# A change to a kernel

A Trainium2 kernel in Tile for eight cores. Each change is traced through the code before it is run; then its result is given, and at the end why.

## The inputs

From the reference program:

~~~python
kernel_name = 'mk_adaln_ffn_d1_seqx_r2_286705'
~~~

The reference program's inputs, by name, type and shape, before any split over the cores:

~~~text
x: bfloat16 [2, 2048, 512]
cond_1024: bfloat16 [2, 512]
L0_cond_Wx: bfloat16 [512, 512]
L0_cond_Wh: bfloat16 [512, 512]
L0_cond_b: bfloat16 [512]
L0_ffn_w1: bfloat16 [2048, 512]
L0_ffn_b1: bfloat16 [2048]
L0_ffn_w2: bfloat16 [512, 2048]
L0_ffn_b2: bfloat16 [512]
~~~

## The kernel

This version passes the check below.

~~~python
import ml_dtypes
import numpy as np
from contextlib import ExitStack
import concourse.bass as bass
import concourse.tile as tile
from concourse import libnrt, mybir
from concourse.replica_groups import get_dma_mask_from_physical
F32 = mybir.dt.float32
F16 = mybir.dt.float16
BF16 = mybir.dt.bfloat16
ALU = mybir.AluOpType
ACTF = mybir.ActivationFunctionType
AX = mybir.AxisListType
ENG = mybir.EngineType
W = 18
L = 8
S = W + L
TOWN = 256
C = TOWN // L
CC = C + 1
HC = -(-S // L)
NT = C + HC
NR = 2 * NT
PITCH = CC + 1
GROUP = [list(range(8))]
MAGIC = 12582912.0
TOL = 2.0 ** -8
def input_shard_spec():
    cores = ("core_a", "core_b", "hbm")
    return {"L0_ffn_w1": (cores, None), "L0_ffn_w2": (cores, None)}
def rank_tables():
    t = np.zeros((8, NR, 2 * NR + 24), np.float32)
    for r in range(8):
        halo = float(r > 0)
        for b in range(2):
            for c in range(C):
                t[r, b * C + c, b * NT + HC + c] = 1.0
            for c in range(HC):
                t[r, 2 * C + b * HC + c, b * NT + c] = halo
            t[r, 0, NR + b * NT:NR + b * NT + HC] = halo
            t[r, 0, NR + b * NT + HC:NR + (b + 1) * NT] = 1.0
        for i in range(24):
            t[r, i, 2 * NR + i] = 1.0 if i >= 8 else float(r == 0)
    return t.astype(ml_dtypes.bfloat16)
def to_first(arm):
    rank = arm.logical % 8
    phys = lambda n: libnrt.logical_to_physical_core_id(n, arm.node_id_4)
    first = phys(arm.logical - rank)
    masks = [get_dma_mask_from_physical(phys(arm.logical - rank + r), first) for r in range(8)]
    return rank, libnrt.PhysicalAddress.from_phys(first, node_id=arm.node_id_4), masks
def kernel(tc, ins, outs):
    nc = tc.nc
    x, cond = ins["x"], ins["cond_1024"]
    Wx, Wh, rb = ins["L0_cond_Wx"], ins["L0_cond_Wh"], ins["L0_cond_b"]
    w1, b1, w2, b2 = ins["L0_ffn_w1"], ins["L0_ffn_b1"], ins["L0_ffn_w2"], ins["L0_ffn_b2"]
    out = outs[0]
    es = ExitStack()
    with es:
        P = es.enter_context(tc.sbuf_pool(name="main", bufs=1))
        rn = ExitStack()
        R = rn.enter_context(tc.sbuf_pool(name="rnn", bufs=1, reuse_waits="tile"))
        hp = rn.enter_context(tc.sbuf_pool(name="hist", bufs=3, reuse_waits="tile"))
        pp = rn.enter_context(tc.psum_pool(name="ring", bufs=1))
        pop = pp.tile([128, 512], F32, name="pop")
        ring = [[None] * 3, [None] * 3]
        for i in (1, 0, 2):
            for b in range(2):
                ring[b][i] = pp.tile([128, 512], F32, name=f"ps{b}{i}")
        tpp = pp.tile([128, 512], F32, name="tpp")
        order_kept = ExitStack()
        order_kept.enter_context(tc.manual_schedule())
        tab_d = nc.inline_tensor(rank_tables(), name="rank_tables")
        eye_d = nc.inline_tensor(np.eye(128, dtype=np.float32), name="eye_f32")
        swap_d = nc.inline_tensor(np.roll(np.eye(128), 64, axis=0).astype(ml_dtypes.bfloat16), name="swap_bf16")
        J0 = (-S) % L
        xo = [R.tile([NR, J0, 512], BF16, name="xo0"), R.tile([NR, L - J0, 512], BF16, name="xo1")]
        tab = R.tile([NR, 2 * NR + 24], BF16, name="tab")
        wxs = R.tile([128, 4, 512], BF16, name="wxs")
        whs = R.tile([128, 4, 512], BF16, name="whs")
        small = R.tile([24, 128], BF16, name="small")
        zero = P.tile([128, 512], BF16, name="zero")
        nc.vector.memset(zero[:], 0.0)
        eye = P.tile([128, 128], F32, name="eye")
        eye255 = P.tile([128, 128], F32, name="eye255")
        biasT = R.tile([128, 4 * NR], F32, name="biasT")
        rbz = R.tile([128, 512], BF16, name="rbz")
        nc.gpsimd.memset(rbz[:], 0.0)
        maskz = R.tile([128, NR], BF16, name="maskz")
        nc.gpsimd.memset(maskz[:], 0.0)
        nc.scalar.dma_start(out=wxs[:], in_=Wx[:, :].rearrange("(k p) h -> p k h", p=128))
        apid = nc.scalar.partition_id()
        nc.scalar.dma_start(out=tab[:], in_=tab_d[bass.ds(apid, 1), :, :].rearrange("o p f -> (o p) f"))
        nc.gpsimd.dma_start(out=rbz[0:1, :], in_=rb[:].unsqueeze(0))
        nc.gpsimd.dma_start(out=small[0:8, :], in_=cond[:, :].rearrange("b (k p) -> (b k) p", p=128))
        nc.gpsimd.dma_start(out=small[8:24, :], in_=b1[:].rearrange("(m p) -> m p", p=128))
        pid = nc.sync.partition_id()
        xv = x[:, :, :].rearrange("b (c j) d -> b c (j d)", j=L)
        hoff = nc.s_assert_within(pid * C - HC * (pid > 0), 0, 7 * C)
        def load_x(part, lo, hi):
            for p0, n, off in ((0, C, pid * C), (2 * C, HC, hoff)):
                nc.sync.dma_start(out=xo[part][p0:p0 + 2 * n, :, :].rearrange("p j d -> p (j d)"),
                                  in_=xv[:, bass.ds(off, n), lo * 512:hi * 512])
        load_x(1, J0, L)
        load_x(0, 0, J0)
        nc.scalar.dma_start(out=whs[:], in_=Wh[:, :].rearrange("(k p) h -> p k h", p=128))
        act0 = R.tile([128, 1], F32, name="act0")
        nc.scalar.activation(act0[:], zero[:, 0:1], ACTF.Tanh)
        w1s = R.tile([128, 2, 512], BF16, name="w1s")
        nc.sync.dma_start(out=w1s[:], in_=w1[:, :].rearrange("(h p) d -> p h d", p=128))
        w2s = P.tile([128, 1024], BF16, name="w2s")
        for h in range(2):
            nc.sync.dma_start(out=w2s[h * 64:(h + 1) * 64, :], in_=w2[:, h * 1024:(h + 1) * 1024])
        nc.sync.dma_start(out=eye[:], in_=eye_d[:, :])
        swap = P.tile([128, 128], BF16, name="swap")
        nc.sync.dma_start(out=swap[:], in_=swap_d[:, :])
        b2s = P.tile([128, 512], BF16, name="b2s")
        nc.sync.dma_start(out=b2s[:], in_=b2[:].unsqueeze(0).broadcast_to([128, 512]))
        xr = P.tile([128, 4, 512], BF16, name="xr")
        for b in range(2):
            nc.sync.dma_start(out=xr[:, 2 * b:2 * b + 2, :], in_=x[b, bass.ds(pid * TOWN, TOWN), :].rearrange(
                "(g p) d -> p g d", p=128))
        xT = [R.tile([128, 4, NR], BF16, name=f"xT{i}") for i in range(3)]
        xw = R.tile([128, L, 4, 2, NT], F32, name="xw")
        h0c = R.tile([128, 4, NR], BF16, name="h0c")
        b1T = P.tile([128, 16], F32, name="b1T")
        hfin = P.tile([128, L, 2, 4, PITCH], F16, name="hfin")
        hwarm = P.tile([128, 2, 4, PITCH], F16, name="hwarm")
        eyeh = P.tile([128, 128], F16, name="eyeh")
        eyeb = P.tile([128, 128], BF16, name="eyeb")
        nc.gpsimd.memset(h0c[:], 0.0)
        pieces = [(g, lo, lo + 256) for g in range(4) for lo in (0, 256)]
        gath = [P.tile([128, 8, hi - lo], BF16, name=f"gath{g}{lo}") for g, lo, hi in pieces]
        for b in range(2):
            for i in range(3):
                for rep in range(1 + (i < 2) + (b > i)):
                    nc.tensor.matmul(ring[b][i][:], lhsT=zero[:, 0:128], rhs=zero[:], start=True, stop=True,
                                     skip_group_check=True)
        order = [(s - S) % L for s in range(L)]
        tbank = lambda i: {1: ring[0][0], 2: ring[0][1]}.get(i, tpp)
        pbank = lambda i: {0: ring[1][1], 1: ring[1][0]}.get(i, pop)
        def turn(i):
            t = tbank(i)
            xs = xo[0][:, order[i], :] if order[i] < J0 else xo[1][:, order[i] - J0, :]
            for k in range(4):
                nc.tensor.matmul(t[:, k * NR:(k + 1) * NR], lhsT=xs[:, k * 128:(k + 1) * 128],
                                 rhs=tab[:, 0:NR], start=True, stop=True, skip_group_check=True)
            v = t[:, 0:4 * NR].rearrange("p (k t) -> p k t", k=4)
            if i == 0:
                nc.vector.tensor_copy(xT[i % 3][:], v)
            else:
                nc.scalar.copy(xT[i % 3][:], v)
        def project(i):
            j = order[i]
            t = pbank(i)
            for m in range(4):
                o = t[:, m * NR:(m + 1) * NR]
                ms = slice(m * 128, (m + 1) * 128)
                for k in range(4):
                    nc.tensor.matmul(o, lhsT=wxs[:, k, ms], rhs=xT[i % 3][:, k, :], start=(k == 0), stop=(k == 3 and j > 0),
                                     skip_group_check=True)
                if j == 0:
                    for k in range(4):
                        nc.tensor.matmul(o, lhsT=whs[:, k, ms], rhs=h0c[:, k, :], start=False, stop=(k == 3),
                                         skip_group_check=True)
            nc.vector.tensor_tensor(xw[:, j].rearrange("p m b t -> p (m b t)"), t[:, 0:4 * NR], biasT[:], ALU.add)
        def xslice(s, b, half):
            t = s - S
            j = t % L
            off = (t - j) // L + HC
            return xw[:, j, 2 * half:2 * half + 2, b, off:off + CC]
        def bank(s, b, half):
            return ring[b][(2 * s + half) % 3][:, 0:2 * CC].rearrange("p (m c) -> p m c", m=2)
        def prefill(s, b, half):
            nc.vector.tensor_copy(bank(s, b, half), xslice(s, b, half))
        def state(s, b):
            if s >= W:
                return hfin[:, s - W, b]
            if s == W - 1:
                return hwarm[:, b]
            return states[s, b][:]
        states = {}
        def step(s, b):
            if s < W - 1:
                states[s, b] = hp.tile([128, 4, PITCH], F16, name=f"h{b}")
            new = state(s, b)
            if s == 0:
                for half in range(2):
                    nc.scalar.activation(new[:, 2 * half:2 * half + 2, 1:], xslice(0, b, half), ACTF.Tanh)
            else:
                old = state(s - 1, b)
                for half in range(2):
                    for k2 in range(2):
                        for mm in range(2):
                            m = 2 * half + mm
                            for k in (2 * k2, 2 * k2 + 1):
                                nc.tensor.matmul(bank(s, b, half)[:, mm, :], lhsT=whs[:, k, m * 128:(m + 1) * 128],
                                                 rhs=old[:, k, 1:], start=False, stop=(k == 3), skip_group_check=True)
                    nc.scalar.activation(new[:, 2 * half:2 * half + 2, 1:], bank(s, b, half), ACTF.Tanh)
            if 0 < s < S - 1:
                prefill(s + 1, b, 0)
                prefill(s + 1, b, 1)
        msg1 = P.tile([128, 1], F16, name="msg1")
        m1 = P.tile([128, 1], F32, name="m1")
        s1 = P.tile([128, 1], F32, name="s1")
        i1 = P.tile([128, 1], F32, name="i1")
        red1 = P.tile([128, 1], F16, name="red1")
        q1a = P.tile([128, L, 2, 4, C], F16, name="q1a")
        q1 = P.tile([128, L, 2, 4, C], BF16, name="q1")
        shared = {}
        sc1 = P.tile([128, 16], F32, name="sc1")
        bq1 = P.tile([128, 16], F32, name="bq1")
        r1 = P.tile([128, 16], F32, name="r1")
        def first_scales(st):
            sw1 = wall1[:, :, 1024:1028].bitcast(F32)
            nc.vector.tensor_scalar(sc1[:].rearrange("p (r h) -> p r h", r=8), sw1, st[:], None, ALU.mult)
            yield
            nc.vector.reciprocal(r1[:], sc1[:])
            yield
            nc.vector.tensor_tensor(bq1[:], b1T[:], r1[:], ALU.mult)
            yield
            nc.vector.tensor_scalar(bq1[:], bq1[:], MAGIC, MAGIC, ALU.add, ALU.subtract)
            yield
            nc.vector.tensor_tensor(bq1[:], bq1[:], sc1[:], ALU.mult)
            yield
        def early_max():
            nc.vector.tensor_reduce(msg1[:], hfin[:, 0, 0, :, 2:], AX.XY, ALU.max)
            shared["g1"] = global_max(msg1[:], 1, "g1", 0.0, F16)
        def early_reduce():
            nc.vector.tensor_reduce(red1[:], shared["g1"][:], AX.X, ALU.max)
        def early_spread():
            nc.tensor.matmul(pop[:, 0:128], lhsT=red1[:].broadcast_to([128, 128]), rhs=eyeh[:], start=True, stop=True,
                             skip_group_check=True)
        def early_scale():
            nc.vector.tensor_reduce(m1[:], pop[:, 0:128], AX.X, ALU.max)
        def early_step():
            nc.vector.tensor_scalar(s1[:], m1[:], 1e-8, 1.0 / 255.0, ALU.max, ALU.mult)
        def early_inverse():
            nc.vector.reciprocal(i1[:], s1[:])
        def q_first(eng, lo, hi, b0=0, b1=2):
            eng.tensor_scalar(q1a[:, lo:hi, b0:b1].rearrange("p j b k c -> p (j b k) c"),
                              hfin[:, lo:hi, b0:b1, :, 2:].rearrange("p j b k c -> p (j b k) c"), i1[:], 1024.0,
                              ALU.mult, ALU.add)
        def q_second(lo, hi):
            nc.vector.tensor_scalar(q1[:, lo:hi].rearrange("p j b k c -> p (j b k c)"),
                                    q1a[:, lo:hi].rearrange("p j b k c -> p (j b k c)"), 1024.0, 1024.0, ALU.max,
                                    ALU.subtract)
        msgw1 = R.tile([128, 1024 + 4], BF16, name="msgw1")
        msgw2 = P.tile([128, 1024 + 256], BF16, name="msgw2")
        wall1 = P.tile([128, 8, 1024 + 4], BF16, name="wall1")
        wall2 = P.tile([128, 8, 1024 + 256], BF16, name="wall2")
        am = P.tile([128, 4], F32, name="am")
        amb = P.tile([128, 1], BF16, name="amb")
        w2row = P.tile([128, 128], F32, name="w2row")
        w2sw = msgw2[:, 1024:1280].bitcast(F32)
        m1536 = P.tile([128, 1], F32, name="m1536")
        nc.gpsimd.memset(m1536[:], -1536.0)
        c1024 = P.tile([128, 1], F32, name="c1024")
        nc.gpsimd.memset(c1024[:], 1024.0)
        inv = P.tile([128, 4], F32, name="inv")
        sw = P.tile([128, 4], F32, name="sw")
        w1q = R.tile([128, 2, 512], F16, name="w1q")
        w2q = P.tile([128, 1024], F16, name="w2q")
        pm = P.tile([128, 8], F32, name="pm")
        def piece_max(i, src):
            nc.vector.tensor_reduce(pm[:, i:i + 1], src, AX.X, ALU.max, apply_absolute_value=True)
        def row_scale(lo, hi, n):
            nc.vector.tensor_scalar(sw[0:n, lo:hi], am[0:n, lo:hi], 1e-8, 1.0 / 127.0, ALU.max, ALU.mult)
            nc.vector.reciprocal(inv[0:n, lo:hi], sw[0:n, lo:hi])
        def w1_max(i):
            piece_max(i, w1s[:, i // 2, (i % 2) * 256:(i % 2) * 256 + 256])
        def w1_turn(hh):
            t = tpp[:].bitcast(F16).rearrange("p (k f) -> p k f", k=4)
            for k in range(4):
                nc.tensor.transpose(t[:, k, hh * 128:(hh + 1) * 128], w1q[:, hh, k * 128:(k + 1) * 128], eyeh[:])
        def w1_out(hh, k):
            c = k * 256 + hh * 128
            nc.vector.tensor_scalar(msgw1[:, c:c + 128], tpp[:].bitcast(F16)[:, c:c + 128], 1536.0, None, ALU.subtract)
        def gather(dst, src, stream):
            with tc.collective(replica_groups=GROUP, shared_outs=[dst], sems=1, stream=stream) as cc:
                inc = cc.remote_dma_broadcast_einops(dst, src, remote_sem=cc.sems[0], repeat="R p f -> S p R f")
                cc.wait_inc(cc.sems[0], inc, acquire=[dst])
        def w1_send():
            nc.vector.tensor_copy(msgw1[:, 1024:1028].bitcast(F32), sw[:, 0:2])
            gather(wall1[:], msgw1[:], "w1")
        def global_max(msgt, n, name, floor, dtype=F32):
            allm = P.tile([128, 8 * n + n], dtype, name=f"allm{name}")
            nc.gpsimd.memset(allm[:, 8 * n:], floor)
            gather(allm[:, 0:8 * n].rearrange("p (r n) -> p r n", r=8), msgt, name)
            return allm
        def w2_max(i):
            piece_max(4 + i, w2s[:, i * 256:(i + 1) * 256])
        def w2_combine():
            nc.vector.tensor_reduce(amb[:], pm[:, 4:8], AX.X, ALU.max)
        def w2_spread():
            nc.tensor.matmul(pop[:, 0:128], lhsT=amb[:].broadcast_to([128, 128]), rhs=eyeb[:], start=True, stop=True,
                             skip_group_check=True)
            nc.tensor.matmul(pop[:, 128:129], lhsT=swap[:], rhs=amb[:], start=True, stop=True, skip_group_check=True)
        def w2_row():
            nc.vector.tensor_copy(w2row[:], pop[:, 0:128])
            nc.vector.tensor_tensor(am[:, 2:3], pop[:, 128:129], amb[:], ALU.max)
        def w2_step():
            nc.vector.tensor_tensor(w2row[:, 0:64], w2row[:, 0:64], w2row[:, 64:128], ALU.max)
            nc.vector.tensor_scalar(sw[:, 2:3], am[:, 2:3], 1e-8, 1.0 / 127.0, ALU.max, ALU.mult)
        def w2_inverse():
            nc.vector.reciprocal(inv[:, 2:3], sw[:, 2:3])
            nc.vector.tensor_scalar(w2sw[:, 0:64], w2row[:, 0:64], 1e-8, 1.0 / 127.0, ALU.max, ALU.mult)
        def w2_inverses(i):
            nc.vector.reciprocal(w2sw[:, 64 + 16 * i:80 + 16 * i], w2sw[:, 16 * i:16 * i + 16])
        def w2_quant():
            for q in range(2):
                nc.gpsimd.tensor_scalar(w2q[:, q * 512:(q + 1) * 512], w2s[:, q * 512:(q + 1) * 512], inv[:, 2:3], 1536.0,
                                        ALU.mult, ALU.add)
        def w2_turn():
            t = tpp[:].bitcast(F16)
            for f in range(8):
                nc.tensor.transpose(t[:, f * 128:(f + 1) * 128], w2q[:, f * 128:(f + 1) * 128], eyeh[:])
        def w2_out(q):
            nc.scalar.activation(msgw2[:, q * 512:(q + 1) * 512], tpp[:].bitcast(F16)[:, q * 512:(q + 1) * 512],
                                 ACTF.Identity, bias=m1536[:])
        def w1_max_all():
            nc.vector.tensor_reduce(am[:, 0:2], pm[:, 0:4].rearrange("p (h i) -> p h i", h=2), AX.X, ALU.max)
            nc.vector.tensor_scalar(sw[:, 0:2], am[:, 0:2], 1e-8, 1.0 / 127.0, ALU.max, ALU.mult)
        def w1_quant():
            nc.vector.reciprocal(inv[:, 0:2], sw[:, 0:2])
            for hh in range(2):
                nc.gpsimd.tensor_scalar(w1q[:, hh, :], w1s[:, hh, :], inv[:, hh:hh + 1], 1536.0, ALU.mult, ALU.add)
        w1_outs = [lambda hh=hh, k=k: w1_out(hh, k) for hh in range(2) for k in range(4)]
        middle = {7: [w1_outs[0]], 8: [w1_outs[2]], 9: [w1_outs[4]], 10: [w1_outs[6]], 12: [w2_spread], 13: [w2_step],
                  S - 5: [early_reduce], S - 4: [early_spread], S - 3: [early_step]}
        extra = {
            1: [lambda: w1_max(0), lambda: w1_max(1), lambda: nc.gpsimd.tensor_copy(eyeh[:], eye[:]),
                lambda: nc.gpsimd.tensor_copy(eyeb[:], eye[:]),
                lambda: nc.gpsimd.tensor_scalar(eye255[:], eye[:], 1.0 / 255.0, None, ALU.mult)],
            2: [lambda: w1_max(2), lambda: w1_max(3)],
            3: [w1_max_all, lambda: w2_max(0)],
            4: [w1_quant, lambda: w2_max(1)],
            5: [lambda: w2_max(2), lambda: w2_max(3)],
            6: [lambda: w1_turn(0)],
            7: [lambda: w1_turn(1), w1_outs[1]],
            8: [w1_outs[3]],
            9: [w1_outs[5]],
            10: [w1_outs[7], w1_send],
            11: [w2_combine],
            12: [w2_row],
            13: [w2_inverse],
            14: [lambda: w2_inverses(0)],
            15: [lambda: w2_inverses(1)],
            16: [lambda: w2_inverses(2)],
            17: [lambda: w2_inverses(3)],
            W: [w2_quant],
            S - 4: [early_scale],
            S - 3: [early_inverse, lambda: q_first(nc.gpsimd, 2, 4)],
            S - 2: [lambda: q_first(nc.vector, 0, 2), lambda: q_second(0, 2)],
        }
        nc.vector.tensor_copy(maskz[0:1, :], tab[0:1, NR:2 * NR])
        notfirst = P.tile([1, 1], F32, name="notfirst")
        nc.gpsimd.tensor_copy(notfirst[:], tab[0:1, NR:NR + 1])
        turn(0)
        for m in range(4):
            nc.tensor.matmul(pop[:, m * NR:(m + 1) * NR], lhsT=rbz[:, m * 128:(m + 1) * 128], rhs=maskz[:], start=True,
                             stop=True, skip_group_check=True)
        nc.scalar.copy(biasT[:], pop[:, 0:4 * NR])
        turn(1)
        project(0)
        project(1)
        for b in range(2):
            for half in range(2):
                prefill(1, b, half)
        nc.tensor.matmul(pop[:, 0:24], lhsT=small[:], rhs=tab[0:24, 2 * NR:2 * NR + 24], start=True, stop=True)
        nc.vector.tensor_copy(h0c[:].rearrange("p k (b t) -> p k b t", b=2)[:, :, :, HC],
                              pop[:, 0:8].rearrange("p (b k) -> p k b", b=2))
        nc.vector.tensor_copy(b1T[:], pop[:, 8:24])
        turn(2)
        for s in range(S):
            step(s, 0)
            if s + 3 < L:
                turn(s + 3)
            if s + 2 < L:
                project(s + 2)
            if s == W:
                early_max()
            for f in middle.get(s, []):
                f()
            step(s, 1)
            for f in extra.get(s, []):
                f()
        w2_turn()
        w2_out(0)
        w2_out(1)
        fscale = first_scales(s1)
        q_first(nc.vector, 4, 6)
        next(fscale)
        q_second(2, 4)
        next(fscale)
        q_second(4, 6)
        next(fscale)
        q_first(nc.vector, 6, 7)
        q_first(nc.vector, 7, 8, 0, 1)
        q_first(nc.vector, 7, 8, 1, 2)
        next(fscale)
        q_second(6, 8)
        next(fscale)
        rn.close()
        ffn = ExitStack()
        fp = ffn.enter_context(tc.psum_pool(name="ffn", bufs=6, reuse_waits="tile"))
        gp = ffn.enter_context(tc.psum_pool(name="gmx", bufs=1, reuse_waits="tile"))
        F = ffn.enter_context(tc.sbuf_pool(name="ffns", bufs=1, reuse_waits="tile"))
        wp = ffn.enter_context(tc.sbuf_pool(name="work", bufs=2, reuse_waits="tile"))
        warm = gp.tile([128, 512], F32, name="warm")
        def keep_warm(n):
            for i in range(n):
                nc.tensor.matmul(warm[:], lhsT=zero[:, 0:128], rhs=zero[:], start=True, stop=True,
                                 skip_group_check=True)
        def scales(col, name, tp):
            st = P.tile([128, 1], F32, name=f"s{name}")
            iv = P.tile([128, 1], F32, name=f"i{name}")
            nc.tensor.matmul(tp[:], lhsT=col.broadcast_to([128, 128]), rhs=eye255[:], start=True, stop=True)
            nc.vector.tensor_reduce(st[:], tp[:], AX.X, ALU.max)
            nc.vector.reciprocal(iv[:], st[:])
            return st, iv
        lall = P.tile([128, 1], F32, name="lall")
        msg2 = P.tile([128, 4], F32, name="msg2")
        dmax = P.tile([128, 1], F32, name="dmax")
        lmax = P.tile([128, 4], F32, name="lmax")
        dv = F.tile([128, 8, C], F32, name="dv")
        def late_max(i):
            nc.vector.tensor_reduce(lmax[:, i:i + 1], hfin[:, 2 * i:2 * i + 2, :, :, 2:].rearrange(
                "p j b m c -> p (j b m) c"), AX.XY, ALU.max)
        def misfit():
            nc.vector.tensor_reduce(dmax[:], dv[:].rearrange("p g c -> p (g c)"), AX.X, ALU.max,
                                    apply_absolute_value=True)
            nc.vector.tensor_reduce(lall[:], lmax[:], AX.X, ALU.max)
            nc.vector.tensor_scalar(lall[:], lall[:], m1[:], 2.0, ALU.is_gt, ALU.mult)
            nc.vector.tensor_scalar(msg2[:, 3:4], dmax[:], 1.0 / TOL, lall[:], ALU.mult, ALU.max)
        h1 = F.tile([128, 16, 512], F32, name="h1")
        vmax = P.tile([128, 17], F32, name="vmax")
        def mm1(pf, fb, k, lo=0, hi=512):
            r, hh = fb // 2, fb % 2
            nc.tensor.matmul(pf[:, lo:hi], lhsT=wall1[:, r, k * 256 + hh * 128:k * 256 + hh * 128 + 128],
                             rhs=q1[:, lo // 64:hi // 64, :, k, :], start=(k == 0), stop=(k == 3))
        vv = P.tile([128, 15], F32, name="vv")
        def relu1(pf, fb, lo=0, hi=512):
            nc.scalar.activation(h1[:, fb, lo:hi], pf[:, lo:hi], ACTF.Relu, bias=bq1[:, fb:fb + 1],
                                 scale=sc1[:, fb:fb + 1])
        def max1(pf, col, lo=0, hi=512):
            nc.vector.tensor_reduce(vmax[:, col:col + 1], pf[:, lo:hi], AX.X, ALU.max)
        def out1(pf, fb, col):
            max1(pf, col)
            relu1(pf, fb)
        def vv_first(lo, hi):
            nc.vector.tensor_tensor(vv[:, lo:hi], vmax[:, lo:hi], sc1[:, lo:hi], ALU.mult)
            nc.vector.tensor_tensor(vv[:, lo:hi], vv[:, lo:hi], bq1[:, lo:hi], ALU.add)
        sw2 = wall2[:, :, 1024:1152].bitcast(F32)
        sw2f = P.tile([128, 512], F32, name="sw2f")
        ub = P.tile([128, 512], F32, name="ub")
        def w2_bias():
            nc.gpsimd.tensor_copy(sw2f[:].rearrange("p (r h) -> p r h", r=8), sw2)
            nc.gpsimd.tensor_tensor(ub[:].rearrange("p (r h) -> p r h", r=8), b2s[:].rearrange("p (r h) -> p r h", r=8),
                                    wall2[:, :, 1152:1280].bitcast(F32), ALU.mult)
        def boundary():
            nc.gpsimd.tensor_tensor(dv[:], hwarm[:, :, :, 2:].rearrange("p b m c -> p (b m) c"),
                                    hfin[:, L - 1, :, :, 1:CC].rearrange("p b m c -> p (b m) c"), ALU.subtract)
        between = {
            13: [lambda: vv_first(0, 14)],
        }
        boundary()
        for i in range(4):
            late_max(i)
        misfit()
        gather(wall2[:], msgw2[:], "w2")
        w2_bias()
        pfs = [fp.tile([128, 512], F32, name="pf") for _ in range(4)]
        for lo in (0, 256):
            for fb in range(4):
                for k in range(4):
                    mm1(pfs[fb], fb, k, lo, lo + 256)
        for fb in range(4):
            out1(pfs[fb], fb, fb)
        for fb in range(4, 14):
            pf = fp.tile([128, 512], F32, name="pf")
            for k in range(4):
                mm1(pf, fb, k)
            out1(pf, fb, fb)
            for f in between.get(fb, []):
                f()
        tails = [(14, 0, 512), (15, 0, 256), (15, 256, 512)]
        for col, (fb, lo, hi) in enumerate(tails):
            pf = fp.tile([128, 512], F32, name="pf")
            for k in range(4):
                mm1(pf, fb, k, lo, hi)
            max1(pf, 14 + col, lo, hi)
            relu1(pf, fb, lo, hi)
            if col == 0:
                nc.gpsimd.tensor_scalar(vv[:, 14:15], vmax[:, 14:15], sc1[:, 14:15], bq1[:, 14:15], ALU.mult, ALU.add)
        nc.vector.tensor_reduce(msg2[:, 0:1], vv[:], AX.X, ALU.max)
        nc.vector.tensor_scalar(msg2[:, 1:3], vmax[:, 15:17], sc1[:, 15:16], bq1[:, 15:16], ALU.mult, ALU.add)
        allm2 = global_max(msg2[:], 4, "g2", 1e-8)
        keep_warm(9)
        red2 = P.tile([128, 1], F32, name="red2")
        allm2v = allm2[:].rearrange("p (r n) -> p r n", n=4)
        nc.vector.tensor_reduce(red2[:], allm2v[:, :, 0:3], AX.XY, ALU.max)
        s2, i2 = scales(red2[:], "2", gp.tile([128, 128], F32, name="gm"))
        keep_warm(4)
        q2 = F.tile([128, 4, 16, 128], BF16, name="q2")
        dred = P.tile([128, 1], F32, name="dred")
        xb = F.tile([128, 4, 512], F32, name="xb")
        bq2 = P.tile([128, 512], F32, name="bq2")
        def quant2(g):
            b, c0 = g // 2, g % 2
            qas = [wp.tile([128, 4, 16, 8], F16, name=f"qa{q}") for q in range(4)]
            def first(q, lo=0, hi=4):
                src = h1[:, 4 * q + lo:4 * q + hi, :].rearrange("p f (j b c) -> p f b c j", j=L, b=2)[
                    :, :, b, c0 * 16:c0 * 16 + 16, :]
                if q % 2 == 0:
                    nc.vector.tensor_scalar(qas[q][:, lo:hi], src, i2[:], 1024.0, ALU.mult, ALU.add)
                else:
                    nc.scalar.activation(qas[q][:, lo:hi], src, ACTF.Identity, bias=c1024[:], scale=i2[:])
            def second(q, lo=0, hi=4):
                nc.vector.tensor_scalar(q2[:, g, 4 * q + lo:4 * q + hi, :],
                                        qas[q][:, lo:hi].rearrange("p f c j -> p f (c j)"), 1024.0, None, ALU.subtract)
            first(1)
            first(3)
            if g == 0:
                first(0, 0, 2)
                first(0, 2, 4)
                second(0, 0, 2)
                second(0, 2, 4)
            else:
                first(0)
                second(0)
            first(2)
            second(1)
            second(2)
            second(3)
        def mm2(po, qs, lo=0, hi=512):
            for fb in range(16):
                c = (fb % 8) * 128 + fb // 8 * 64
                nc.tensor.matmul(po[:, lo:hi], lhsT=qs[:, fb, :], rhs=wall2[:, lo // 64:hi // 64, c:c + 64],
                                 start=(fb == 0), stop=(fb == 15))
        def out2(po, i):
            g, lo, hi = pieces[i]
            ot = wp.tile([128, 512], F32, name="ot")
            nc.vector.scalar_tensor_tensor(out=ot[:, lo:hi], in0=po[:, lo:hi], scalar=s2[:], in1=sw2f[:, lo:hi],
                                           op0=ALU.mult, op1=ALU.mult)
            nc.vector.tensor_tensor(gath[i][:, 0, :], ot[:, lo:hi], xb[:, g, lo:hi], ALU.add)
        def store(dst, src):
            st = nc.sync.dma_start(out=dst, in_=src).ins
            tc.declare_no_dep(st, group="stores", reason="the stores write disjoint blocks of the output")
            tc.add_to_no_dep_group("stores", st)
        def deliver():
            with tc.collective(replica_groups=GROUP, shared_outs=[t[:, 1:, :] for t in gath], sems=len(pieces),
                               stream="out") as cc:
                for arm in tc.SwitchCoreId([ENG.Pool, ENG.SP], n=512):
                    rank, pa, masks = to_first(arm)
                    if rank == 0:
                        cc.wait_entry_barrier(synchronizes=[])
                    for i, (g, lo, hi) in enumerate(pieces):
                        if rank > 0:
                            cc.remote_dma(gath[i][:, rank, :], gath[i][:, 0, :], remote_sem=cc.sems[i], pid=pa.pnc,
                                          routing_id=pa.rid, dma_engine_mask=masks[rank])
                            continue
                        cc.wait_inc(cc.sems[i], sum(bin(m).count("1") for m in masks[1:]), acquire=[gath[i][:, 1:, :]])
                        store(out[g // 2, :, lo:hi].rearrange("(r h p) d -> h p r d", r=8, p=128)[g % 2], gath[i][:])
        flag = P.tile([1, 1], mybir.dt.int32, name="flag")
        def verdict():
            tp = gp.tile([128, 128], F32, name="gm")
            nc.tensor.matmul(tp[:], lhsT=dred[:].broadcast_to([128, 128]), rhs=eye[:], start=True, stop=True)
            nc.vector.tensor_reduce(dred[:], tp[:], AX.X, ALU.max)
            nc.vector.tensor_scalar(flag[:], dred[0:1, :], 1.0, notfirst[:], ALU.is_le, ALU.max)
        quant2(0)
        def second_bias(st, iv):
            nc.vector.tensor_scalar(bq2[:], ub[:], iv[:], MAGIC, ALU.mult, ALU.add)
            nc.vector.tensor_scalar(bq2[:], bq2[:], MAGIC, st[:], ALU.subtract, ALU.mult)
            nc.vector.tensor_tensor(bq2[:], bq2[:], sw2f[:], ALU.mult)
        second_bias(s2, i2)
        nc.vector.tensor_tensor(xb[:, 0, :], xr[:, 0, :], bq2[:], ALU.add)
        for g in range(1, 4):
            nc.gpsimd.tensor_tensor(xb[:, g, :], xr[:, g, :], bq2[:], ALU.add)
        for i, (g, lo, hi) in enumerate(pieces):
            po = fp.tile([128, 512], F32, name="pf")
            mm2(po, q2[:, g], lo, hi)
            if i == 2:
                nc.vector.tensor_reduce(dred[:], allm2v[:, 0:8, 3], AX.X, ALU.max)
            if g < 3 and lo == 0:
                quant2(g + 1)
            out2(po, i)
        verdict()
        order_kept.close()
        deliver()
        fits = nc.values_load(flag[:])
        ffn.close()
        def in_sequence():
            fb_pool = ExitStack()
            Q = fb_pool.enter_context(tc.sbuf_pool(name="seq", bufs=1))
            QP = fb_pool.enter_context(tc.psum_pool(name="seqp", bufs=1))
            T, BLK = 2048, 32
            wx = Q.tile([128, 4, 512], BF16, name="wx2")
            wh = Q.tile([128, 4, 512], BF16, name="wh2")
            rbb = Q.tile([128, 4], BF16, name="rbb")
            rbt = Q.tile([128, 4], F32, name="rbt")
            h0 = Q.tile([128, 4, 2], BF16, name="h0")
            eyeb = Q.tile([64, 64], BF16, name="eyeb")
            nc.sync.dma_start(out=wx[:], in_=Wx[:, :].rearrange("(k p) h -> p k h", p=128))
            nc.sync.dma_start(out=wh[:], in_=Wh[:, :].rearrange("(k p) h -> p k h", p=128))
            for m in range(4):
                nc.sync.dma_start(out=rbb[:, m:m + 1], in_=rb[m * 128:(m + 1) * 128].unsqueeze(1))
                for b in range(2):
                    nc.sync.dma_start(out=h0[:, m, b:b + 1], in_=cond[b, m * 128:(m + 1) * 128].unsqueeze(1))
            nc.vector.tensor_copy(rbt[:], rbb[:])
            nc.vector.tensor_copy(eyeb[:], eye[0:64, 0:64])
            hs = Q.tile([128, T * 8], F16, name="hs")
            hprev = Q.tile([128, 4, 2], F16, name="hprev")
            add0 = Q.tile([128, 4, 2], F32, name="add0")
            mx = Q.tile([128, 1], F32, name="mx")
            mb = Q.tile([128, 1], F32, name="mb")
            mx2 = Q.tile([128, 1], F32, name="mx2")
            nc.vector.memset(hprev[:], 0.0)
            nc.vector.memset(mx[:], 1e-8)
            nc.vector.memset(mx2[:], 1e-8)
            z = [QP.tile([128, 4, 2], F32, name=f"z{i}") for i in range(2)]
            pa = QP.tile([128, 512], F32, name="pa")
            pb = [QP.tile([128, 512], F32, name=f"pb{i}") for i in range(2)]
            def recur(zt, w, rhs):
                for m in range(4):
                    for k in range(4):
                        nc.tensor.matmul(zt[:, m, :], lhsT=w[:, k, m * 128:(m + 1) * 128], rhs=rhs[:, k, :],
                                         start=(k == 0), stop=(k == 3))
            recur(z[0], wh, h0)
            nc.vector.tensor_copy(add0[:], z[0][:])
            xin = Q.tile([2 * BLK, 512], BF16, name="xin")
            xt = Q.tile([128, 4, 2 * BLK], BF16, name="xt")
            xwb = Q.tile([128, 4, 2, BLK], F32, name="xwb")
            hb = Q.tile([128, BLK, 4, 2], F16, name="hb")
            pre = [Q.tile([128, 4, 2], F32, name=f"pre{i}") for i in range(2)]
            with tc.For_i(0, T // BLK, 1) as i:
                for b in range(2):
                    nc.sync.dma_start(out=xin[b * BLK:(b + 1) * BLK, :], in_=x[b, bass.ds(i * BLK, BLK), :])
                for k in range(4):
                    nc.tensor.matmul(pa[:, k * 64:(k + 1) * 64], lhsT=xin[:, k * 128:(k + 1) * 128], rhs=eyeb[:],
                                     start=True, stop=True)
                nc.vector.tensor_copy(xt[:].rearrange("p k t -> p (k t)"), pa[:, 0:256])
                for m in range(4):
                    for k in range(4):
                        nc.tensor.matmul(pb[0][:, m * 64:(m + 1) * 64], lhsT=wx[:, k, m * 128:(m + 1) * 128],
                                         rhs=xt[:, k, :], start=(k == 0), stop=(k == 3))
                for m in range(4):
                    nc.vector.tensor_scalar(xwb[:, m].rearrange("p b t -> p (b t)"), pb[0][:, m * 64:(m + 1) * 64],
                                            rbt[:, m:m + 1], None, ALU.add)
                nc.vector.tensor_tensor(xwb[:, :, :, 0], xwb[:, :, :, 0], add0[:], ALU.add)
                nc.vector.memset(add0[:], 0.0)
                for t in range(BLK):
                    zt = z[t % 2]
                    recur(zt, wh, hprev if t == 0 else hb[:, t - 1])
                    nc.vector.tensor_tensor(pre[t % 2][:], zt[:], xwb[:, :, :, t], ALU.add)
                    nc.scalar.activation(hb[:, t], pre[t % 2][:], ACTF.Tanh)
                nc.vector.tensor_copy(hprev[:], hb[:, BLK - 1])
                flat = hb[:].rearrange("p t k b -> p (t k b)")
                nc.vector.tensor_reduce(mb[:], flat, AX.X, ALU.max)
                nc.vector.tensor_tensor(mx[:], mx[:], mb[:], ALU.max)
                nc.vector.tensor_copy(hs[:, bass.ds(i * BLK * 8, BLK * 8)], flat)
            st1, iv1 = scales(mx[:], "1s", pa[:, 0:128])
            for _ in first_scales(st1):
                pass
            hx = Q.tile([128, 16, 512], F32, name="hx")
            qh = Q.tile([128, 512], F16, name="qh")
            qx = Q.tile([128, 4, 512], BF16, name="qx")
            def hidden(i):
                hv = hs[:, bass.ds(i * 2048, 2048)].rearrange("p (t k b) -> p k b t", k=4, b=2)
                for k in range(4):
                    nc.vector.tensor_scalar(qh[:].rearrange("p (b t) -> p b t", b=2), hv[:, k], iv1[:], 1024.0,
                                            ALU.mult, ALU.add)
                    nc.vector.tensor_scalar(qx[:, k], qh[:], 1024.0, 1024.0, ALU.max, ALU.subtract)
                for fb in range(16):
                    pf = pb[fb % 2]
                    for k in range(4):
                        c = k * 256 + fb % 2 * 128
                        nc.tensor.matmul(pf[:], lhsT=wall1[:, fb // 2, c:c + 128], rhs=qx[:, k], start=(k == 0),
                                         stop=(k == 3))
                    nc.scalar.activation(hx[:, fb], pf[:], ACTF.Relu, bias=bq1[:, fb:fb + 1], scale=sc1[:, fb:fb + 1])
            with tc.For_i(0, 8, 1) as i:
                hidden(i)
                for q in range(4):
                    nc.vector.tensor_reduce(mb[:], hx[:, 4 * q:4 * q + 4].rearrange("p f t -> p (f t)"), AX.X, ALU.max)
                    nc.vector.tensor_tensor(mx2[:], mx2[:], mb[:], ALU.max)
            st2, iv2 = scales(mx2[:], "2s", pa[:, 0:128])
            second_bias(st2, iv2)
            qa = Q.tile([128, 16, 128], F16, name="qa")
            qb = Q.tile([128, 16, 128], BF16, name="qb")
            xg = Q.tile([128, 512], BF16, name="xg")
            ot = Q.tile([128, 512], F32, name="ots")
            ob = Q.tile([128, 512], BF16, name="obs")
            with tc.For_i(0, 8, 1) as i:
                hidden(i)
                for g in range(4):
                    rows = bass.ds(i * 256 + g % 2 * 128, 128)
                    nc.sync.dma_start(out=xg[:], in_=x[g // 2, rows, :])
                    nc.vector.tensor_scalar(qa[:], hx[:, :, g * 128:(g + 1) * 128], iv2[:], 1024.0, ALU.mult, ALU.add)
                    nc.vector.tensor_scalar(qb[:], qa[:], 1024.0, None, ALU.subtract)
                    mm2(pa, qb)
                    nc.vector.scalar_tensor_tensor(out=ot[:], in0=pa[:], scalar=st2[:], in1=sw2f[:], op0=ALU.mult,
                                                   op1=ALU.mult)
                    nc.vector.tensor_tensor(ot[:], ot[:], bq2[:], ALU.add)
                    nc.vector.tensor_tensor(ob[:], ot[:], xg[:], ALU.add)
                    nc.sync.dma_start(out=out[g // 2, rows, :], in_=ob[:])
            fb_pool.close()
        with tc.If(fits == 0):
            in_sequence()
~~~

## The check

Each version is built for the chip and then run in the instruction-level simulator with its race detector on. The run must end, and the outputs must be finite and agree with the reference within bounds. A version can fail by a data race, a semaphore race, a deadlock, NaN or inf, wrong values, a read of memory that it has not written, or a refusal by the build. The simulator fills memory that was never written with NaN and refuses most reads of bytes that still belong to an earlier tile. Tile gives a tile its slot at its first write; tiles of one tag take their slots in the order in which the code first writes them, while other ready work may be reordered; a deadlock over slots is found when the kernel is built.

## Change 1, to the kernel above

~~~diff
--- before.py
+++ after.py
@@ -12,7 +12,7 @@
 ACTF = mybir.ActivationFunctionType
 AX = mybir.AxisListType
 ENG = mybir.EngineType
-W = 18
+W = 17
 L = 8
 S = W + L
 TOWN = 256
@@ -33,10 +33,10 @@
     for r in range(8):
         halo = float(r > 0)
         for b in range(2):
-            for c in range(C):
-                t[r, b * C + c, b * NT + HC + c] = 1.0
-            for c in range(HC):
-                t[r, 2 * C + b * HC + c, b * NT + c] = halo
+            for c in range(NT):
+                src = c if r else c - HC
+                if src >= 0:
+                    t[r, b * NT + src, b * NT + c] = 1.0
             t[r, 0, NR + b * NT:NR + b * NT + HC] = halo
             t[r, 0, NR + b * NT + HC:NR + (b + 1) * NT] = 1.0
         for i in range(24):
@@ -59,7 +59,7 @@
         P = es.enter_context(tc.sbuf_pool(name="main", bufs=1))
         rn = ExitStack()
         R = rn.enter_context(tc.sbuf_pool(name="rnn", bufs=1, reuse_waits="tile"))
-        hp = rn.enter_context(tc.sbuf_pool(name="hist", bufs=3, reuse_waits="tile"))
+        hp = rn.enter_context(tc.sbuf_pool(name="hist", bufs=4, reuse_waits="tile"))
         pp = rn.enter_context(tc.psum_pool(name="ring", bufs=1))
         pop = pp.tile([128, 512], F32, name="pop")
         ring = [[None] * 3, [None] * 3]
@@ -73,7 +73,8 @@
         eye_d = nc.inline_tensor(np.eye(128, dtype=np.float32), name="eye_f32")
         swap_d = nc.inline_tensor(np.roll(np.eye(128), 64, axis=0).astype(ml_dtypes.bfloat16), name="swap_bf16")
         J0 = (-S) % L
-        xo = [R.tile([NR, J0, 512], BF16, name="xo0"), R.tile([NR, L - J0, 512], BF16, name="xo1")]
+        parts = [(J0, L), (0, 2), (2, J0)]
+        xo = [R.tile([NR, hi - lo, 512], BF16, name=f"xo{lo}") for lo, hi in parts]
         tab = R.tile([NR, 2 * NR + 24], BF16, name="tab")
         wxs = R.tile([128, 4, 512], BF16, name="wxs")
         whs = R.tile([128, 4, 512], BF16, name="whs")
@@ -95,13 +96,9 @@
         nc.gpsimd.dma_start(out=small[8:24, :], in_=b1[:].rearrange("(m p) -> m p", p=128))
         pid = nc.sync.partition_id()
         xv = x[:, :, :].rearrange("b (c j) d -> b c (j d)", j=L)
-        hoff = nc.s_assert_within(pid * C - HC * (pid > 0), 0, 7 * C)
-        def load_x(part, lo, hi):
-            for p0, n, off in ((0, C, pid * C), (2 * C, HC, hoff)):
-                nc.sync.dma_start(out=xo[part][p0:p0 + 2 * n, :, :].rearrange("p j d -> p (j d)"),
-                                  in_=xv[:, bass.ds(off, n), lo * 512:hi * 512])
-        load_x(1, J0, L)
-        load_x(0, 0, J0)
+        hoff = nc.s_assert_within(pid * C - HC * (pid > 0), 0, 7 * C - HC)
+        for t, (lo, hi) in zip(xo, parts):
+            nc.sync.dma_start(out=t[:].rearrange("p j d -> p (j d)"), in_=xv[:, bass.ds(hoff, NT), lo * 512:hi * 512])
         nc.scalar.dma_start(out=whs[:], in_=Wh[:, :].rearrange("(k p) h -> p k h", p=128))
         act0 = R.tile([128, 1], F32, name="act0")
         nc.scalar.activation(act0[:], zero[:, 0:1], ACTF.Tanh)
@@ -121,18 +118,17 @@
                 "(g p) d -> p g d", p=128))
         xT = [R.tile([128, 4, NR], BF16, name=f"xT{i}") for i in range(3)]
         xw = R.tile([128, L, 4, 2, NT], F32, name="xw")
-        h0c = R.tile([128, 4, NR], BF16, name="h0c")
+        h0c = R.tile([128, 4, 2], BF16, name="h0c")
         b1T = P.tile([128, 16], F32, name="b1T")
         hfin = P.tile([128, L, 2, 4, PITCH], F16, name="hfin")
         hwarm = P.tile([128, 2, 4, PITCH], F16, name="hwarm")
         eyeh = P.tile([128, 128], F16, name="eyeh")
         eyeb = P.tile([128, 128], BF16, name="eyeb")
-        nc.gpsimd.memset(h0c[:], 0.0)
         pieces = [(g, lo, lo + 256) for g in range(4) for lo in (0, 256)]
         gath = [P.tile([128, 8, hi - lo], BF16, name=f"gath{g}{lo}") for g, lo, hi in pieces]
         for b in range(2):
             for i in range(3):
-                for rep in range(1 + (i < 2) + (b > i)):
+                for rep in range(1 + (i + b < 2)):
                     nc.tensor.matmul(ring[b][i][:], lhsT=zero[:, 0:128], rhs=zero[:], start=True, stop=True,
                                      skip_group_check=True)
         order = [(s - S) % L for s in range(L)]
@@ -140,7 +136,7 @@
         pbank = lambda i: {0: ring[1][1], 1: ring[1][0]}.get(i, pop)
         def turn(i):
             t = tbank(i)
-            xs = xo[0][:, order[i], :] if order[i] < J0 else xo[1][:, order[i] - J0, :]
+            xs = next(t[:, order[i] - lo, :] for t, (lo, hi) in zip(xo, parts) if lo <= order[i] < hi)
             for k in range(4):
                 nc.tensor.matmul(t[:, k * NR:(k + 1) * NR], lhsT=xs[:, k * 128:(k + 1) * 128],
                                  rhs=tab[:, 0:NR], start=True, stop=True, skip_group_check=True)
@@ -156,32 +152,48 @@
                 o = t[:, m * NR:(m + 1) * NR]
                 ms = slice(m * 128, (m + 1) * 128)
                 for k in range(4):
-                    nc.tensor.matmul(o, lhsT=wxs[:, k, ms], rhs=xT[i % 3][:, k, :], start=(k == 0), stop=(k == 3 and j > 0),
+                    nc.tensor.matmul(o, lhsT=wxs[:, k, ms], rhs=xT[i % 3][:, k, :], start=(k == 0), stop=(k == 3),
                                      skip_group_check=True)
-                if j == 0:
-                    for k in range(4):
-                        nc.tensor.matmul(o, lhsT=whs[:, k, ms], rhs=h0c[:, k, :], start=False, stop=(k == 3),
-                                         skip_group_check=True)
             nc.vector.tensor_tensor(xw[:, j].rearrange("p m b t -> p (m b t)"), t[:, 0:4 * NR], biasT[:], ALU.add)
         def xslice(s, b, half):
             t = s - S
             j = t % L
             off = (t - j) // L + HC
             return xw[:, j, 2 * half:2 * half + 2, b, off:off + CC]
+        together = range(1, L - 2)
+        def both(s, half):
+            return ring[half][(2, 0, 1)[(s - 1) % 3]][:, 0:4 * CC].rearrange("p (m b c) -> p m b c", m=2, b=2)
         def bank(s, b, half):
             return ring[b][(2 * s + half) % 3][:, 0:2 * CC].rearrange("p (m c) -> p m c", m=2)
         def prefill(s, b, half):
             nc.vector.tensor_copy(bank(s, b, half), xslice(s, b, half))
+        def prefill_both(s, half):
+            t = s - S
+            off = (t - t % L) // L + HC
+            nc.vector.tensor_copy(both(s, half), xw[:, t % L, 2 * half:2 * half + 2, :, off:off + CC])
+        def step_both(s):
+            new, old = pair(s), pair(s - 1)
+            for half in range(2):
+                for k2 in range(2):
+                    for mm in range(2):
+                        m = 2 * half + mm
+                        for k in (2 * k2, 2 * k2 + 1):
+                            nc.tensor.matmul(both(s, half)[:, mm], lhsT=whs[:, k, m * 128:(m + 1) * 128],
+                                             rhs=old[:, :, k, 1:], start=False, stop=(k == 3), skip_group_check=True)
+                nc.scalar.activation(new[:, :, 2 * half:2 * half + 2, 1:].rearrange("p b m c -> p m b c"), both(s, half),
+                                     ACTF.Tanh)
+        def pair(s):
+            if s >= W:
+                return hfin[:, s - W]
+            if s == W - 1:
+                return hwarm[:]
+            if s not in states:
+                states[s] = hp.tile([128, 2, 4, PITCH], F16, name="h")
+            return states[s][:]
         def state(s, b):
-            if s >= W:
-                return hfin[:, s - W, b]
-            if s == W - 1:
-                return hwarm[:, b]
-            return states[s, b][:]
+            return pair(s)[:, b]
         states = {}
         def step(s, b):
-            if s < W - 1:
-                states[s, b] = hp.tile([128, 4, PITCH], F16, name=f"h{b}")
             new = state(s, b)
             if s == 0:
                 for half in range(2):
@@ -196,7 +208,7 @@
                                 nc.tensor.matmul(bank(s, b, half)[:, mm, :], lhsT=whs[:, k, m * 128:(m + 1) * 128],
                                                  rhs=old[:, k, 1:], start=False, stop=(k == 3), skip_group_check=True)
                     nc.scalar.activation(new[:, 2 * half:2 * half + 2, 1:], bank(s, b, half), ACTF.Tanh)
-            if 0 < s < S - 1:
+            if together[-1] < s < S - 1:
                 prefill(s + 1, b, 0)
                 prefill(s + 1, b, 1)
         msg1 = P.tile([128, 1], F16, name="msg1")
@@ -345,8 +357,7 @@
             13: [w2_inverse],
             14: [lambda: w2_inverses(0)],
             15: [lambda: w2_inverses(1)],
-            16: [lambda: w2_inverses(2)],
-            17: [lambda: w2_inverses(3)],
+            16: [lambda: w2_inverses(2), lambda: w2_inverses(3)],
             W: [w2_quant],
             S - 4: [early_scale],
             S - 3: [early_inverse, lambda: q_first(nc.gpsimd, 2, 4)],
@@ -363,25 +374,40 @@
         turn(1)
         project(0)
         project(1)
-        for b in range(2):
-            for half in range(2):
-                prefill(1, b, half)
         nc.tensor.matmul(pop[:, 0:24], lhsT=small[:], rhs=tab[0:24, 2 * NR:2 * NR + 24], start=True, stop=True)
-        nc.vector.tensor_copy(h0c[:].rearrange("p k (b t) -> p k b t", b=2)[:, :, :, HC],
-                              pop[:, 0:8].rearrange("p (b k) -> p k b", b=2))
+        nc.vector.tensor_copy(h0c[:], pop[:, 0:8].rearrange("p (b k) -> p k b", b=2))
         nc.vector.tensor_copy(b1T[:], pop[:, 8:24])
         turn(2)
+        for m in range(4):
+            for k in range(4):
+                nc.tensor.matmul(pop[:, 32 + 2 * m:34 + 2 * m], lhsT=whs[:, k, m * 128:(m + 1) * 128], rhs=h0c[:, k, :],
+                                 start=(k == 0), stop=(k == 3), skip_group_check=True)
+        start = xw[:, 0, :, :, HC]
+        nc.vector.tensor_tensor(start, start, pop[:, 32:40].rearrange("p (m b) -> p m b", b=2), ALU.add)
+        for half in range(2):
+            prefill_both(1, half)
         for s in range(S):
-            step(s, 0)
+            if s in together:
+                step_both(s)
+                for half in range(2):
+                    if s + 1 in together:
+                        prefill_both(s + 1, half)
+            else:
+                step(s, 0)
             if s + 3 < L:
                 turn(s + 3)
             if s + 2 < L:
                 project(s + 2)
+            if s == together[-1]:
+                for b in range(2):
+                    for half in range(2):
+                        prefill(s + 1, b, half)
             if s == W:
                 early_max()
             for f in middle.get(s, []):
                 f()
-            step(s, 1)
+            if s not in together:
+                step(s, 1)
             for f in extra.get(s, []):
                 f()
         w2_turn()
~~~

### Trace

1. The hunks in order.
 - `W` 18 to 17.
 - `rank_tables` selection rows are reordered.
 - `hist` has 4 bufs instead of 3.
 - `xo` becomes three tiles from `parts`, with one DMA each at `hoff`.
 - `h0c` becomes [128,4,2] and its memset is dropped.
 - The zero matmul count changes.
 - `turn` picks its tile by `parts`.
 - `project` loses its `h0c` branch.
 - `both`, `prefill_both`, `step_both` and `pair` are added. `state` and `step` change.
 - `extra` keys 16 and 17 are merged.
 - Prologue: four groups into `pop[:, 32:40]`, an add into `xw`, and `prefill_both(1)`.
 - The loop is split by `together`.

2. Constants. S = 25, HC = ceil(25/8) = 4, NT = 36, NR = 72, CC = 33, J0 = (-25)%8 = 7. `parts` = (7,8),(0,2),(2,7), which covers j = 0..7 once. `order` = 7,0,1,2,3,4,5,6. The generator in `turn` has its own `t`, so the bank `t` of the function is not overwritten. Every order value finds a tile.

3. Is the x load in bounds? `hoff` is 0 for rank 0, 28 for rank 1 and 7*32-4 = 220 for rank 7. 220+36 = 256, exactly the chunk count 2048/8. The destination is 72 partitions from a [2,36,...] source, all written before the K=72 matmul reads them. The step over partitions is in dim 0 alone.

4. Does the table match that load? For r>0 row b*36+c feeds column b*36+c, and column 0 is chunk 32r-4. For r=0 column c takes row c-4, so columns 0..3 are zero and column 4 is chunk 0. Rows 32..35 get weight zero on finite data. The mask row 0 is unchanged in form and gives halo columns no bias on rank 0.

5. Time mapping. s=0: t=-25, j=7, off 0. s=1: j=0, off 1. s=9: j=0, off 2. s=16: j=7, off 2. s=17: j=0, off 3. s=24: j=7, off 3, columns 3..35, the last of 36. In `boundary`, `hwarm` lanes 1..32 are chunks 3..34 at j=7 and `hfin[:,7]` lanes 0..31 are chunks 3..34 at j=7. They agree.

6. The initial state. The new `h0c` copy writes all 8 elements, so the removed memset leaves no hole. `pop[:, 0:8]` is (b k), rearranged to k b. The matmuls write column 32+2m+b, and `start` is `xw[:,0,:,:,HC]`, shape [128,4,2]. j=0 belongs to `project(1)`, already done. The add reads one PSUM input and one SBUF input, within the VectorE limit of a single PSUM tensor. On ranks above 0 the table's first 8 diagonals are zero, so the addend is zero. Column 4 at j=0 is met by lane 3 at s=1, lane 2 at s=9 and lane 1 at s=17, each with the term included. `prefill_both(1)` comes after the add.

7. Could the `pop` reuse race? `b1T` reads `pop[:, 8:24]` while the PE next writes 32:40 of the same bank. Tile tracks overlap by bank and orders the two engines. `start=True` clears bits only, and the earlier values stay readable.

8. Banks of `both`: s=1 uses ring[h][2], s=2 [0], s=3 [1], s=4 [2], s=5 [0]. Width 4*33 = 132 fp32, inside 512. `prefill(6,b,·)` writes ring[b][0] and ring[b][1]. The tanh of s=5 reads ring[h][0] for both values of h, and it is issued earlier, so the overwrite is a tracked dependency. `step(6)` then prefills s=7 into ring[b][2] and ring[b][0] after its own reads. No bank is prefilled before its last reader in program order.

9. Are the written bits set where `start=False` matmuls add? The zero matmuls set all 512 columns of six banks, each still run at least once. Then `turn(1)` hits ring[0][0], `turn(2)` ring[0][1], `project(0)` ring[1][1], `project(1)` ring[1][0]. The Trainium skill's PSUM page says each `first_mm` clears the whole bank's bits in the written quadrants, so afterwards only columns 216:288 have them. The first k=0 matmul of s=2 and s=3 then overwrites the prefilled x term, in both mm ranges.

10. What does that cost? Those matmuls set the bits over 0:132, so from s=4 on all banks add properly, and the later `bank` range 0:66 lies inside. s=1 uses ring[h][2], untouched and correct. The parent loses terms the same way at s=1 half 1 and s=2, since it starts on ring[b][0] and ring[b][1]. Lost terms are finite and lie in warm-up. The new version has correct steps s=4..16, thirteen, before the first kept state at s=17; the parent has s=3..17, fifteen. Rank 0 lanes 1 and 2, which need the exact start, meet it at s=17 and s=9, and their earlier states are zero anyway.

11. Could the shorter warm-up give wrong output? `misfit` measures `hwarm` against the previous lane's converged state, scaled by 1/TOL. Above 1, `flag` becomes 0 on rank 0 and `in_sequence` recomputes everything. So either the error is under 2^-8 or the slow path writes the output. Residual error below that threshold is the same allowance as in the parent. The size of the contraction cannot be formed from the code.

12. Are the xw slices ready? `prefill_both(2)` at s=1 needs j=1 from `project(2)` at s=0. `prefill_both(5)` at s=4 needs j=4 from `project(5)` at s=3. `prefill(6)` at s=5 needs j=5 from `project(6)` at s=4. `prefill(7)` at s=6 needs j=6 from `project(7)` at s=5. All precede. `xT` still rotates by three: `turn(3)` writes `xT[0]` after `project(0)`.

13. History tiles. `pair` makes one [128,2,4,34] tile per s<16 on tag `h`, four slots. s=4 takes s=0's slot, whose last reader is s=1. No cycle. `step(0,0)` creates it and `step(0,1)` reuses the same entry. Column 0 is never written, and every reader starts at 1 or 2. Space: 4*544 = 2176 B against 6*288 = 1728 with each tile padded to a multiple of 32 B, while `h0c` drops 544 B. Negligible.

14. Operands of `step_both`. The rhs `old[:, :, k, 1:]` is [128,2,33] and the output 66 contiguous columns. The tanh uses three free dims on both sides, m b c. `hfin` is never reached by `step_both`, since `together` is 1..5.

15. Schedule keys. 16 holds both inverses, W=17 `w2_quant`, no duplicates. `early_max` at 17 reads `hfin[:,0,0]` after `step(17,0)`. Reduce 20, spread and scale 21, step and inverse 22, and `q_first(2,4)` at 22 reads states of s=19 and 20. All written.

16. Weighing. No unordered access, missing writer or illegal operand was found. The riskiest new access is the accumulation onto prefilled ring banks at s=2 and s=3 whose bits the prologue cleared. It stays harmless because those steps are warm-up and `misfit` guards the remainder. The forecast is a pass, with residual doubt on convergence and on that fallback.

Verdict before the run: it passes the check (chance of passing: 85 in 100).

### Result

The version passed the check.

## Why change 1 passed

A near version read memory that it had not written, or went out of bounds:

~~~text
concourse.bass_interp.WorkerFailure: Worker process crashed during simulation: 1 (exit code 1), 2 (exit code 1), 3 (exit code 1), 4 (exit code 1), 5 (exit code 1), 6 (exit code 1), 7 (exit code 1), 8 (exit code 1)
Worker 1 raised RuntimeError: Attempt to read data for sbuf tensor h0c_187 (id: 29) accessed memory that's uninitialized
(The other workers' errors are in this exception's `raised`, and on stderr.)
~~~

From that version to this one:

~~~diff
--- before.py
+++ after.py
@@ -153,10 +153,6 @@
                 ms = slice(m * 128, (m + 1) * 128)
                 for k in range(4):
-                    nc.tensor.matmul(o, lhsT=wxs[:, k, ms], rhs=xT[i % 3][:, k, :], start=(k == 0), stop=(k == 3 and j > 0),
+                    nc.tensor.matmul(o, lhsT=wxs[:, k, ms], rhs=xT[i % 3][:, k, :], start=(k == 0), stop=(k == 3),
                                      skip_group_check=True)
-                if j == 0:
-                    for k in range(4):
-                        nc.tensor.matmul(o.rearrange("p (b t) -> p b t", b=2)[:, :, HC], lhsT=whs[:, k, ms],
-                                         rhs=h0c[:, k, :], start=False, stop=(k == 3), skip_group_check=True)
             nc.vector.tensor_tensor(xw[:, j].rearrange("p m b t -> p (m b t)"), t[:, 0:4 * NR], biasT[:], ALU.add)
         def xslice(s, b, half):
@@ -379,11 +375,16 @@
         project(0)
         project(1)
+        nc.tensor.matmul(pop[:, 0:24], lhsT=small[:], rhs=tab[0:24, 2 * NR:2 * NR + 24], start=True, stop=True)
+        nc.vector.tensor_copy(h0c[:], pop[:, 0:8].rearrange("p (b k) -> p k b", b=2))
+        nc.vector.tensor_copy(b1T[:], pop[:, 8:24])
+        turn(2)
+        for m in range(4):
+            for k in range(4):
+                nc.tensor.matmul(pop[:, 32 + 2 * m:34 + 2 * m], lhsT=whs[:, k, m * 128:(m + 1) * 128], rhs=h0c[:, k, :],
+                                 start=(k == 0), stop=(k == 3), skip_group_check=True)
+        start = xw[:, 0, :, :, HC]
+        nc.vector.tensor_tensor(start, start, pop[:, 32:40].rearrange("p (m b) -> p m b", b=2), ALU.add)
         for half in range(2):
             prefill_both(1, half)
-        nc.tensor.matmul(pop[:, 0:24], lhsT=small[:], rhs=tab[0:24, 2 * NR:2 * NR + 24], start=True, stop=True)
-        nc.vector.tensor_copy(h0c[:],
-                              pop[:, 0:8].rearrange("p (b k) -> p k b", b=2))
-        nc.vector.tensor_copy(b1T[:], pop[:, 8:24])
-        turn(2)
         for s in range(S):
             if s in together:
~~~

The weak place is the initial state `h0c`, whose `memset` the change drops. With `W = 17`, S is 25 and `order` starts 7, 0, so the j = 0 projection is `project(1)`, traced before `nc.vector.tensor_copy(h0c[:], ...)`.

The near version still had `if j == 0:` matmuls reading `rhs=h0c[:, k, :]` inside `project`. They therefore read a tile that nothing had written yet, and the message names it: `h0c_187`, "uninitialized". Tile's own tracking makes a read wait only for a write traced before it; the later copy could not help.

This version removes those matmuls. It copies all 4 by 2 elements first, then multiplies `whs` by `h0c` into `pop[:, 32:40]`, adds the result to `xw[:, 0, :, :, HC]`, and only then calls `prefill_both(1, half)`. The start term thus reaches `xw` before its first reader.

In the passing kernel before the change, S was 26 and j = 0 fell to `project(2)`, inside the loop after the copy; `nc.gpsimd.memset(h0c[:], 0.0)` also covered the elements that the copy left alone.

The deciding rule, no read before the first write in program order, comes from the check and the message.

On a chip. No chip run of this version is shown, and a pass in the simulator leaves that open.

The trace in hindsight. The forecast was right. Step 6 decided it: "The new `h0c` copy writes all 8 elements", with the add before `prefill_both(1)`. It did not spell out that the copy precedes the `h0c` matmuls, though the printed order shows it.

Step 10 is false in "The parent loses terms the same way at s=1 half 1 and s=2": for s=2, half 0 uses ring index 4 % 3 = 1, a cleared bank, but half 1 uses 5 % 3 = 2, which was not cleared. Only half 0 loses its term.

The pass settles for the simulator step 11's doubt whether the output stays within bounds. Which path wrote it, and the terms lost at s=2 and s=3, are not shown by the run.

To carry over. When a warm-up length changes, recompute which prologue call handles j = 0. If a `memset` is dropped as well, check that every read of that tile is traced after its full write.
